# Second layer norm statistics moved from VectorE to ScalarE and GpSimd, router bias folded into the PSUM accumulation, and the routing schedule shifted

A Trainium2 kernel in raw Bass, reviewed for correctness before it was run.

## The reference

~~~python
import numpy as np
import jax
import jax.numpy as jnp
def _softmax(x, axis=-1):
    return jax.nn.softmax(x, axis=axis)
def _gelu(x):
    return jax.nn.gelu(x, approximate=True)
def _silu(x):
    return jax.nn.silu(x)
def _sigmoid(x):
    return jax.nn.sigmoid(x)
def _layernorm(x, axis=-1, eps=1e-05):
    m = jnp.mean(x, axis=axis, keepdims=True)
    v = jnp.var(x, axis=axis, keepdims=True)
    return (x - m) / jnp.sqrt(v + eps)
def _scatter_add(tgt, idx, src, axis=0):
    return tgt.at[idx].add(src)
def _segment_sum(src, seg, n):
    return jax.ops.segment_sum(src, seg, n)
kernel_name = 'mk_adj_ffn_d1_adj_r2_d3022d'
def setup_inputs(seed: int=0):
    np.random.seed(seed)
    _w = jnp.asarray
    def _rec_inputs():
        import jax
        import jax.numpy as jnp
        _gk = jax.random.key(seed)
        x = -0.0005207 + 1.001 * jax.random.normal(jax.random.fold_in(_gk, 1), (2048, 128), jnp.float32)
        _w = (1.0 + jnp.arange(2048, dtype=jnp.float32)) ** (-0.5)
        _w = _w / _w.mean()
        _pij = jnp.clip(0.00195312 * _w[:, None] * _w[None, :], 0.0, 1.0)
        _a = jax.random.uniform(jax.random.fold_in(_gk, 2), (2048, 2048)) < _pij
        adj = _a.astype(jnp.int32)
        return (x, adj)
    x, adj = _rec_inputs()
    def _L0_gnn_setup():
        import jax, jax.numpy as jnp
        import numpy as np
        N = 4096
        D_IN = 128
        D_OUT = 128
        NEG_INF = -9000000000000000.0
        key = jax.random.key(seed)
        k1, k2, k3, k4 = jax.random.split(key, 4)
        node_features = jax.random.normal(k1, (N, D_IN), dtype=jnp.float32)
        adjacency_matrix = jax.random.randint(k2, (N, N), 0, 2, dtype=jnp.int32)
        W = jax.random.normal(k3, (D_OUT, D_IN), dtype=jnp.float32) / np.sqrt(D_IN)
        b_W = jnp.zeros((D_OUT,), dtype=jnp.float32)
        a_vec = jax.random.normal(k4, (2 * D_OUT,), dtype=jnp.float32) / np.sqrt(2 * D_OUT)
        b_a = jnp.zeros((1,), dtype=jnp.float32)
        return {'node_features': node_features, 'adjacency_matrix': adjacency_matrix, 'W': W, 'b_W': b_W, 'a_vec': a_vec, 'b_a': b_a}
    _L0_gnn_all = _L0_gnn_setup()
    _L0_gnn_in = {k: v for k, v in _L0_gnn_all.items() if k in ('W', 'b_W', 'a_vec', 'b_a')}
    del _L0_gnn_all
    def _L0_ffn_setup():
        import jax, jax.numpy as jnp
        import numpy as np
        D_IN, D_HID, D_OUT = (128, 256, 128)
        N_EXPERTS, TOP_K = (64, 2)
        B, S = (8, 2048)
        key = jax.random.key(seed)
        ks = jax.random.split(key, 8)
        scale_in = 1.0 / np.sqrt(D_IN)
        scale_hid = 1.0 / np.sqrt(D_HID)
        return {'x': jax.random.normal(ks[0], (B, S, D_IN), dtype=jnp.float32), 'Wr': jax.random.uniform(ks[1], (D_IN, N_EXPERTS), jnp.float32, -scale_in, scale_in), 'br': jax.random.uniform(ks[2], (N_EXPERTS,), jnp.float32, -scale_in, scale_in), 'W1': jax.random.uniform(ks[3], (N_EXPERTS, D_IN, D_HID), jnp.float32, -scale_in, scale_in), 'b1': jax.random.uniform(ks[4], (N_EXPERTS, D_HID), jnp.float32, -scale_in, scale_in), 'W2': jax.random.uniform(ks[5], (N_EXPERTS, D_HID, D_OUT), jnp.float32, -scale_hid, scale_hid), 'b2': jax.random.uniform(ks[6], (N_EXPERTS, D_OUT), jnp.float32, -scale_hid, scale_hid)}
    _L0_ffn_all = _L0_ffn_setup()
    _L0_ffn_in = {k: v for k, v in _L0_ffn_all.items() if k in ('Wr', 'br', 'W1', 'b1', 'W2', 'b2')}
    del _L0_ffn_all
    return {'x': x, 'adj': adj, 'L0_gnn_W': _L0_gnn_in['W'], 'L0_gnn_b_W': _L0_gnn_in['b_W'], 'L0_gnn_a_vec': _L0_gnn_in['a_vec'], 'L0_gnn_b_a': _L0_gnn_in['b_a'], 'L0_ffn_Wr': _L0_ffn_in['Wr'], 'L0_ffn_br': _L0_ffn_in['br'], 'L0_ffn_W1': _L0_ffn_in['W1'], 'L0_ffn_b1': _L0_ffn_in['b1'], 'L0_ffn_W2': _L0_ffn_in['W2'], 'L0_ffn_b2': _L0_ffn_in['b2']}
def reference(x, adj, L0_gnn_W, L0_gnn_b_W, L0_gnn_a_vec, L0_gnn_b_a, L0_ffn_Wr, L0_ffn_br, L0_ffn_W1, L0_ffn_b1, L0_ffn_W2, L0_ffn_b2):
    import jax
    import jax.numpy as jnp
    def _L0_gnn_ref(node_features, adjacency_matrix, W, b_W, a_vec, b_a):
        import jax, jax.numpy as jnp
        import numpy as np
        N = 4096
        D_IN = 128
        D_OUT = 128
        NEG_INF = -9000000000000000.0
        h = node_features @ W.T + b_W
        a1, a2 = (a_vec[:D_OUT], a_vec[D_OUT:])
        e = (h @ a1)[:, None] + (h @ a2)[None, :] + b_a[0]
        e = jnp.where(e > 0, e, 0.2 * e)
        scores = jnp.where(adjacency_matrix > 0, e, jnp.float32(NEG_INF))
        attention = jax.nn.softmax(scores, axis=1)
        h_prime = attention @ h
        return h_prime
    def _L0_ffn_ref(x, Wr, br, W1, b1, W2, b2):
        import jax, jax.numpy as jnp
        import numpy as np
        D_IN, D_HID, D_OUT = (128, 256, 128)
        N_EXPERTS, TOP_K = (64, 2)
        B, S = (8, 2048)
        Bx, Sx, D = x.shape
        xf = x.reshape(-1, D)
        T = xf.shape[0]
        E = Wr.shape[1]
        logits = xf @ Wr + br
        topk_logits, topk_idx = jax.lax.top_k(logits, TOP_K)
        gates = jax.nn.softmax(topk_logits, axis=1)
        combine = jnp.zeros((T, E), xf.dtype).at[jnp.arange(T)[:, None], topk_idx].add(gates)
        out = jnp.zeros((T, W2.shape[-1]), xf.dtype)
        for e in range(E):
            h = jax.nn.relu(xf @ W1[e] + b1[e])
            y = h @ W2[e] + b2[e]
            out = out + combine[:, e:e + 1] * y
        return out.reshape(Bx, Sx, -1)
    x = x + _L0_gnn_ref(_layernorm(x, axis=-1), adj, L0_gnn_W, L0_gnn_b_W, L0_gnn_a_vec, L0_gnn_b_a)
    x = x + _L0_ffn_ref(_layernorm(x, axis=-1)[None], L0_ffn_Wr, L0_ffn_br, L0_ffn_W1, L0_ffn_b1, L0_ffn_W2, L0_ffn_b2)[0]
    return x
_drawn_inputs = setup_inputs
def setup_inputs(seed=0):
    import zlib
    import numpy as np
    out = dict(_drawn_inputs(seed))
    spreads = {'L0_gnn_b_W': (0.0, 0.1)}
    factors = {'L0_ffn_b1': 4.594}
    for name, (base, spread) in spreads.items():
        noise = np.random.default_rng([zlib.crc32(name.encode()), seed]).standard_normal(out[name].shape)
        drawn = base * np.exp(spread * noise) if base else spread * noise
        out[name] = jnp.asarray(drawn.astype(out[name].dtype))
    for name, factor in factors.items():
        out[name] = (out[name] * factor).astype(out[name].dtype)
    return out
~~~

## The kernel before

This version passed the check below.

Parts that the change does not touch are left out, as marked.

~~~python
from contextlib import ExitStack
import concourse.bass as bass
from concourse import mybir
def build(nc, x, adj, weights, biases, w1, b1, w2, b2, out):
    F32, BF16, I32, U32 = mybir.dt.float32, mybir.dt.bfloat16, mybir.dt.int32, mybir.dt.uint32
    ALU, ACT = mybir.AluOpType, mybir.ActivationFunctionType
    AX = mybir.AxisListType
    P = 128
    N, D = x.shape
    T = N // P
    E = b2.shape[0]
    HID = w2.shape[2] * P
    HB = HID // P
    TOPK = 2
    GRP = 4
    START = [0, 4, 8, 10, 12, 14, 15, T]
    NG = len(START) - 1
    SIZE = [START[q + 1] - START[q] for q in range(NG)]
    SLOT = [0, GRP, 0, 2, GRP, GRP + 2, GRP + 3]
    COUNTED = 2
    LAST = [START[q + 1] - 1 for q in range(NG)]
    PLACED = [(0, 0, 8), (0, 1, 9), (0, 2, 10), (0, 3, 11), (1, 4, 12), (1, 5, 13), (1, 6, 13), (1, 7, 14), (2, 8, 15)]
    LNS = [(t, t + 2) for t in range(0, T - 2, 2)] + [(T - 2, T - 1), (T - 1, T)]
    CB = 4
    ROW = D + 2
    ID_COL, GATE_COL = D, D + 1
    NB = TOPK * N // P + 1
    NG2 = (NB + 1) // 2
    STRIDE = N + 2
    DUMP = TOPK * N
    PAIRS = NB + E - 1
    UH, UY, UG = 4, 2, 8
    UW, RING, LATE = 4, 48, 4
    PACK = 4
    WORDS = -(-PAIRS // PACK)
    TAB = PACK * WORDS
    assert TOPK * E == P and TAB <= P and NB <= 64 and E <= 64
    EPS = 1e-5
    SLOPE = 0.2
    PENALTY = 2.0 ** 53
    HIGHEST = 3.0e38
    MAGIC = 1.5 * 2.0 ** 23
    ROUND = (P - 1) / (2.0 * P)
    AHEAD = 3
    ctx = ExitStack()
    with ctx:
        def sb(name, shape, dt=F32):
            return ctx.enter_context(nc.sbuf_tensor(name, shape, dt))
        def sem(name):
            return ctx.enter_context(nc.semaphore(name))
        table = nc.dram_tensor("table", (E * STRIDE + TOPK * P, ROW), I32, kind="Internal").ap()
        result = nc.dram_tensor("result", (DUMP + E + TOPK * P, D), F32, kind="Internal").ap()
        HEAD = 8
        arena = sb("arena", [P, HEAD * HID + 12 * N + 2 * T])
        def carver(at):
            def carve(width, *dims):
                view = arena[:, at[0]:at[0] + width]
# ... lines 58 to 130 left out
        expo = sb("expo", [P, T])
        wts = sb("wts", [P, 2 * D + E + 4])
        w_s, wt_s, wr_s = wts[:, 0:D], wts[:, D:2 * D + 1], wts[:, 2 * D + 1:2 * D + 1 + E]
        a_s, bw_c = wts[:, 2 * D + 1 + E:2 * D + 3 + E], wts[:, 2 * D + 3 + E:2 * D + 4 + E]
        a_sum = sb("a_sum", [P, 1])
        bss = sb("bss", [P, D + 1 + E])
        hbias, br_s = bss[:, 0:D + 1], bss[:, D + 1:D + 1 + E]
        b2_s = sb("b2_s", [TOPK * E, D])
        st = sb("st", [P, T, 6])
        mv = sb("mv", [P, T, 2])
        ve = sb("ve", [P, T])
        rstd = sb("rstd", [P, T])
        st2, mv2, ve2, rstd2 = st, mv, ve, rstd
        tneg = sb("tneg", [P, T])
        r8 = sb("r8", [P, T])
        c_lo = sb("c_lo", [P, T])
        rinv = sb("rinv", [P, T])
        lg = sb("lg", [P, GRP, E])
        top8 = sb("top8", [P, GRP, 8])
        idx8 = sb("idx8", [P, GRP, 8], U32)
        idxf = sb("idxf", [P, T, TOPK])
        hot = sb("hot", [P, TOPK, 2 * GRP, E])
        both = sb("both", [P, 2 * GRP, E], BF16)
        cnt = sb("cnt", [P, COUNTED + 1, E], BF16)
        cnt_t = sb("cnt_t", [P, 2, E], BF16)
        rk = sb("rk", [P, TOPK, GRP, E])
        rank = sb("rank", [P, TOPK, GRP])
        pos = sb("pos", [P, T, TOPK], I32)
        gd = sb("gd", [P, GRP])
        ge = sb("ge", [P, GRP])
        gs = sb("gs", [P, GRP])
        gate = sb("gate", [P, TOPK, T])
        nm2 = sb("nm2", [P, T])
        bank = [ctx.enter_context(nc.psum_tensor(f"bank{i}", [P, 512], F32)) for i in range(8)]
        OB, M0, M1 = bank[4:6], bank[6], bank[7]
        LB, RB = [M0] * (NG - 1) + [bank[1]], [M1] * (NG - 1) + [bank[2]]
# ... lines 167 to 202 left out
        s_pen = sem("s_pen")
        s_z = sem("s_z")
        s_s8 = sem("s_s8")
        s_rv = sem("s_rv")
        s_lo = sem("s_lo")
        s_low = sem("s_low")
        s_lk = sem("s_lk")
        s_pt = sem("s_pt")
        s_ea = sem("s_ea")
        s_o = sem("s_o")
        s_ri = sem("s_ri")
        s_x1 = sem("s_x1")
        s_st2 = sem("s_st2")
        s_mv2 = sem("s_mv2")
        s_ve2 = sem("s_ve2")
        s_rstd2 = sem("s_rstd2")
        s_row = sem("s_row")
        s_x2t = sem("s_x2t")
        s_x2s = sem("s_x2s")
        s_lgp = sem("s_lgp")
        s_lg = sem("s_lg")
        s_dve = sem("s_dve")
        s_gd = sem("s_gd")
        s_ge = sem("s_ge")
        s_gate = sem("s_gate")
        s_both = sem("s_both")
# ... lines 229 to 291 left out
        def _(sp):
            xt = x.rearrange("(p t) d -> p t d", p=P)
            for c in range(4):
                sp.dma_start(xs[:, 4 * c:4 * c + 4, :], xt[:, 4 * c:4 * c + 4, :]).then_inc(d_x[c], 16)
            for k in range(TOPK):
                sp.dma_start(b2_s[k * E:(k + 1) * E, :], b2).then_inc(d_bias, 16)
# ... lines 298 to 323 left out
            for c in range(4):
                sp.wait_ge(s_f2, c + 1)
                sp.dma_start(ot[:, 4 * c:4 * c + 4, :], xs[:, 4 * c:4 * c + 4, :]).then_inc(d_out, 16)
            sp.wait_ge(d_out, 64)
        @block.gpsimd
        def _(pool):
            def link(ins, n=[0]):
                n[0] += 1
                ins.then_inc(s_pl, 1)
# ... lines 333 to 348 left out
            pool.iota(ids[:, :, :], pattern=[[1, T], [N, TOPK]], base=0, channel_multiplier=T)
            link(pool.iota(pidx_i[:, :], pattern=[[1, 1]], base=0, channel_multiplier=1))
            pool.tensor_copy(iota_p[:, :], iota_i[:, :])
            pool.tensor_copy(pidx[:, :], pidx_i[:, :])
# ... lines 353 to 355 left out
            for c in range(4):
                pool.wait_ge(s_stat, c + 1)
                ct = slice(4 * c, 4 * c + 4)
                pool.tensor_tensor(rstd[:, ct], ve[:, ct], expo[:, ct], ALU.pow).then_inc(s_rstd, 1)
                pool.wait_ge(s_rstd, c + 1)
                pool.tensor_tensor(nm2[:, ct], nm2[:, ct], rstd[:, ct], ALU.mult).then_inc(s_nm, 1)
                if c == 0:
                    load(1)
            load(2)
            load(3)
            def rstd_of(i):
                t0, t1 = LNS[i]
                pool.wait_ge(s_ve2, i + 1)
                pool.tensor_tensor(rstd2[:, t0:t1], ve2[:, t0:t1], expo[:, t0:t1], ALU.pow).then_inc(s_rstd2, 1)
                pool.wait_ge(s_rstd2, i + 1)
                pool.tensor_tensor(nm2[:, t0:t1], nm2[:, t0:t1], rstd2[:, t0:t1], ALU.mult).then_inc(s_nm2, 1)
            def counts(q):
                pool.wait_ge(s_both, q + 1)
                b = both[:, kept(q), :]
                acc = cnt[:, q, :]
                for g in range(SIZE[q] - 1):
                    link(pool.tensor_tensor(cnt_t[:, g % 2, :], acc, b[:, g, :], ALU.add))
                    acc = cnt_t[:, g % 2, :]
                pool.tensor_tensor(cnt[:, q + 1, :], acc, b[:, SIZE[q] - 1, :], ALU.add).then_inc(s_cnt, 1)
            def place(q, t):
                pool.wait_ge(s_pos, q + 1)
                for k in range(TOPK):
                    pool.indirect_dma_start(table[:, :], bass.IndirectOffsetOnAxis(pos[:, t, k:k + 1], 0),
                                            rows_out[:, t, k, :].bitcast(I32), None).then_inc(d_put, 16)
            load(4)
            pool.tensor_copy(before_f[0:E, :], before[0:E, 0:E])
            pool.tensor_copy(upto_f[0:E, :], upto[0:E, 0:E])
            pool.tensor_scalar(upto_h[0:E, :], upto[0:E, 0:E], 0.5, None, ALU.mult)
            pool.tensor_scalar(part[:, :], iota_p[0:E, :], -1.0 / P, ROUND, ALU.mult, ALU.add)
            pool.tensor_scalar(first_row[:, :], pidx[0:E, :], float(STRIDE), -0.5, ALU.mult, ALU.add)
            pool.memset(turn_e[:, :], -1.0)
            pool.iota(steps_i[:, 0:TAB], pattern=[[1, TAB]], base=int(MAGIC), channel_multiplier=-1)
            pool.iota(steps_i[:, TAB:TAB + NB], pattern=[[1, NB]], base=int(MAGIC), channel_multiplier=0)
            link(pool.iota(steps_i[:, TAB + NB:TAB + NB + NG2], pattern=[[P, NG2]], base=0, channel_multiplier=1))
            pool.affine_select(out=turn_e[:, :], in_=turn_e[:, :], compare_op=ALU.not_equal, fill=RING - 1.0,
                               base=1 - RING, pattern=[[1, 1]], channel_multiplier=1)
            pool.tensor_copy(steps[:, :], steps_i[:, :]).then_inc(s_tri, 1)
            pool.wait_ge(s_tri, 1)
            for s in range(T):
                if s + 5 < T:
                    load(s + 5)
                if s >= 4 and s % 2 == 0:
                    rstd_of(s // 2 - 2)
                for q in range(COUNTED):
                    if s == LAST[q] + 4:
                        counts(q)
                for q, t, at in PLACED:
                    if s == at:
                        place(q, t)
            rstd_of(6)
            place(2, 9)
            rstd_of(7)
            for t in (10, 11):
                place(3, t)
            rstd_of(8)
            for q in range(4, NG):
                for t in range(START[q], START[q + 1]):
                    place(q, t)
            pool.wait_ge(s_rows, 1)
            pool.wait_ge(s_pad, 1)
            pool.indirect_dma_start(table[:, :], bass.IndirectOffsetOnAxis(pad_at[:, 0:1], 0),
                                    padrow[0:E, 0, :].bitcast(I32), None).then_inc(d_put, 16)
            pool.wait_ge(s_gidx, 1)
            pool.wait_ge(d_tail, 16)
# ... lines 425 to 434 left out
            for b in range(NB):
# ... lines 436 to 439 left out
                else:
                    pairs_through = pool.value_load(rtab[:, b:b + 1], min_val=1, max_val=PAIRS)
                    pool.wait_ge(e_acc, pairs_through)
                    pool.nop(nofuse=True)
                    pool.tensor_scalar(y_all[:, b, :], y_all[:, b, :], slot_gate[:, b:b + 1], None, ALU.mult).then_inc(e_gated, 1)
                    pool.wait_ge(e_gated, b + 1)
                pool.indirect_dma_start(result[:, :], bass.IndirectOffsetOnAxis(slot_id[:, b:b + 1], 0),
                                        y_all[:, b, :], None).then_inc(e_put, 16)
        @block.scalar
        def _(act):
            act.dma_start(wts[:, :], weights).then_inc(d_wts, 16)
            act.dma_start(bss[:, :], biases.to_broadcast([P, D + 1 + E])).then_inc(d_bss, 16)
            act.wait_ge(d_wts, 16)
            act.activation(a2rep[:, :], a_s[:, 1:2].to_broadcast([P, P]), ACT.Copy)
            act.activation(bwrep[:, :], bw_c[:, 0:1].to_broadcast([P, P]), ACT.Copy)
            act.activation(a_sum[:, :], a_s[:, 0:1], ACT.Identity, bias=a_s[:, 1:2]).then_inc(s_prep, 1)
            def scale(c):
                act.wait_ge(s_nm, c + 1)
                for t in range(4 * c, 4 * c + 4):
                    ins = act.activation(xh[:, t, :], xs[:, t, :], ACT.Identity, bias=nm2[:, t:t + 1], scale=rstd[:, t:t + 1])
                ins.then_inc(s_norm, 1)
            def trow_evac(b):
                act.wait_ge(s_tr, b + 1)
                act.activation(trow[:, 512 * b:512 * b + 512], bank[b][:, :], ACT.Copy, scale=-1.0).then_inc(s_trs, 1)
            scale(0)
            act.wait_ge(s_wa, 1)
            act.wait_ge(d_bss, 16)
            act.activation(a2w[:, :], bank[4][:, 0:P], ACT.Copy)
            act.activation(wt_s[:, D:D + 1], bank[5][:, 0:1], ACT.Copy)
            act.activation(hbias[:, D:D + 1], bank[6][:, 0:1], ACT.Identity, bias=hbias[:, D:D + 1]).then_inc(s_was, 1)
            act.wait_ge(s_was, 1)
            act.activation(lift[:, :], hbias[:, D:D + 1], ACT.Copy, scale=1.0 - SLOPE).then_inc(s_lift, 1)
            scale(1)
            scale(2)
# ... lines 474 to 479 left out
            def h_evac(c):
                act.wait_ge(s_h, c + 1)
                act.activation(h[:, 2 * c:2 * c + 2, 0:D + 1],
                               bank[4 + c % 4][:, 0:2 * (D + 1)].rearrange("p (t d) -> p t d", t=2), ACT.Copy).then_inc(s_hs, 1)
            def slope(t0, t1):
                act.wait_ge(s_hs, t1 // 2)
                act.activation(s8[:, t0:t1], h[:, t0:t1, D], ACT.Identity, bias=lift[:, 0:1], scale=1.0 - SLOPE).then_inc(s_s8, 1)
            h_evac(0)
            h_evac(1)
# ... lines 489 to 492 left out
            def scores(t):
# ... lines 494 to 496 left out
                    slope(4, T)
                if t in (0, 4):
                    act.wait_ge(s_s8, 1 + t // 4)
                act.wait_ge(s_z, t + 1)
                act.activation(r8[:, t:t + 1], tneg[:, t:t + 1], ACT.Relu, bias=s8[:, t:t + 1], scale=SLOPE - 1.0).then_inc(s_rv, 1)
                act.wait_ge(s_rv, t + 1)
                act.activation(c_lo[:, t:t + 1], tneg[:, t:t + 1], ACT.Identity, bias=r8[:, t:t + 1], scale=-SLOPE).then_inc(s_lo, 1)
                act.wait_ge(s_lo, t + 1)
                act.activation(low(t), z_r[:, t % 3, :], ACT.Identity, bias=c_lo[:, t:t + 1], scale=SLOPE).then_inc(s_low, 1)
            def evac(t):
                for b in range(4):
                    for q in range(NG):
                        if b == 2 and t == LAST[q] + 2:
                            route_a(q)
                    act.wait_ge(s_pt, 4 * t + b + 1)
                    if t >= 2:
                        act.wait_ge(s_o, t - 1)
                    act.activation(pt_r[:, t % 2, CB * b:CB * b + CB, :].rearrange("p c i -> p (c i)"),
                                   bank[b][:, :], ACT.Exp, scale=-1.0).then_inc(s_ea, 1)
            def norm(t):
                act.wait_ge(s_nm2, t // 2 + 1 if t < T - 1 else T // 2 + 1)
                act.activation(rows_out[:, t, :, 0:D],
                               xs[:, t, :].rearrange("p (k d) -> p k d", k=1).to_broadcast([P, TOPK, D]),
                               ACT.Identity, bias=nm2[:, t:t + 1], scale=rstd2[:, t:t + 1]).then_inc(s_row, 1)
            def route_a(q):
                act.wait_ge(s_x2t, q + 1)
                n = SIZE[q] * P
                act.activation(x2T[:, 0:n], LB[q][:, 0:n], ACT.Copy).then_inc(s_x2s, 1)
            def route_b(q):
                n = SIZE[q]
                act.wait_ge(s_gd, q + 1)
                act.activation(ge[:, 0:n], gd[:, 0:n], ACT.Exp).then_inc(s_ge, 1)
            for s in range(T):
                scores(s)
                if s == 1:
                    act.wait_ge(s_rows, 1)
                    act.dma_start(table[E * STRIDE:E * STRIDE + TOPK * P, :].rearrange("(p j) w -> p (j w)", j=TOPK),
                                  padrow[:, 1:1 + TOPK, :].rearrange("p j w -> p (j w)").bitcast(I32)).then_inc(d_tail, 16)
                if s >= 4 and s % 2 == 0:
                    norm(s - 4)
                    norm(s - 3)
                if s >= 1:
                    evac(s - 1)
                for q in range(NG):
                    if s == LAST[q] + 4:
                        route_b(q)
            norm(T - 4)
            norm(T - 3)
            evac(T - 1)
            norm(T - 2)
            route_a(5)
            route_b(4)
            norm(T - 1)
            route_b(5)
            route_a(6)
            route_b(6)
            for b0, b1_ in ((0, 16), (16, NB)):
                act.activation(y_all[:, b0:b1_, :],
                               ident[:, :].rearrange("p (b d) -> p b d", b=1).to_broadcast([P, b1_ - b0, D]), ACT.Copy, scale=0.0).then_inc(s_zero, 1)
            act.wait_ge(s_tp, 6)
            act.activation(b1p[:, :, :], b1_at.rearrange("p (b i) -> p b i", b=HB), ACT.Copy).then_inc(s_b1, 1)
            def x_evac(g):
                act.wait_ge(e_xt, g + 1)
                act.activation(xT_all[:, 2 * P * g:2 * P * g + 2 * P].rearrange("p (h j i) -> p h j i", h=2, j=2),
                               xp(g).rearrange("p (j h i) -> p h j i", h=2, j=2), ACT.Copy).then_inc(e_xts, 1)
            def relu(p):
                act.wait_ge(e_h, p + 1)
                act.activation(hT[:, p % UH, 0, :], hp(p, 0), ACT.Relu, bias=b1p[:, 0, p:p + 1]).then_inc(e_ha, 1)
            def fetch(p):
                if RING <= p < E and (p - RING) % LATE == 0:
                    act.wait_ge(d_late1[(p - RING) // LATE], 16)
                if p >= UW:
# ... lines 569 to 589 left out
        def _(dve):
            chain = [0]
            def link(ins):
                chain[0] += 1
                ins.then_inc(s_dve, 1)
                dve.wait_ge(s_dve, chain[0])
            def stats(c):
# ... lines 597 to 603 left out
                dve.tensor_scalar(nm2[:, 4 * c:4 * c + 4], mv[:, 4 * c:4 * c + 4, 0], -1.0, None, ALU.mult)
                dve.tensor_scalar(ve[:, 4 * c:4 * c + 4], mv[:, 4 * c:4 * c + 4, 1], EPS, None, ALU.add).then_inc(s_stat, 1)
            def xT_evac(b):
                dve.wait_ge(s_xT, b + 1)
# ... lines 608 to 632 left out
            def penalty(t):
                dve.wait_ge(d_adj[t % 4], 16 * (t // 4 + 1))
                if t >= 2:
                    dve.wait_ge(s_z, t - 1)
                dve.tensor_scalar(pen[:, t % 2, :], adj_r[:, t % 4, :], 0, PENALTY, ALU.is_le, ALU.mult).then_inc(s_pen, 1)
            def scores(t):
                if t == 0:
# ... lines 640 to 642 left out
                dve.wait_ge(s_pen, t + 1)
                dve.tensor_tensor_reduce(out=z_r[:, t % 3, :], in0=pen[:, t % 2, :], in1=trow[:, :], scale=1.0,
                                         scalar=HIGHEST, op0=ALU.add, op1=ALU.min, accum_out=tneg[:, t:t + 1]).then_inc(s_z, 1)
            def leaky(t):
                dve.wait_ge(s_low, t + 1)
                z = z_r[:, t % 3, :]
                dve.scalar_tensor_tensor(z, z, tneg[:, t:t + 1], low(t), ALU.subtract, ALU.min).then_inc(s_lk, 1)
            def residual(t):
                dve.wait_ge(s_o, t + 1)
                dve.reciprocal(rinv[:, t:t + 1], OB[t % 2][:, D + 1:D + 2]).then_inc(s_ri, 1)
                dve.wait_ge(s_ri, t + 1)
                if t == 0:
                    dve.wait_ge(s_lifted, 1)
                dve.scalar_tensor_tensor(xs[:, t, :], OB[t % 2][:, 0:D], rinv[:, t:t + 1], xs[:, t, :],
                                         ALU.mult, ALU.add).then_inc(s_x1, 1)
                dve.wait_ge(s_x1, t + 1)
                dve.bn_stats(st2[:, t, :], xs[:, t, :]).then_inc(s_st2, 1)
                dve.wait_ge(s_st2, t + 1)
                dve.bn_aggr(mv2[:, t, :], st2[:, t, :]).then_inc(s_mv2, 1)
                for i, (t0, t1) in enumerate(LNS):
                    if t == t1 - 1:
                        dve.wait_ge(s_mv2, t1)
                        dve.tensor_scalar(nm2[:, t0:t1], mv2[:, t0:t1, 0], -1.0, None, ALU.mult)
                        dve.tensor_scalar(ve2[:, t0:t1], mv2[:, t0:t1, 1], EPS, None, ALU.add).then_inc(s_ve2, 1)
            def top2(q):
                n = SIZE[q]
                dve.wait_ge(s_lgp, q + 1)
                dve.tensor_tensor(lg[:, 0:n, :], LB[q][:, 0:n * E].rearrange("p (g e) -> p g e", g=n),
                                  br_s[:, :].rearrange("p (g e) -> p g e", g=1).to_broadcast([P, n, E]), ALU.add).then_inc(s_lg, 1)
                dve.wait_ge(s_lg, q + 1)
                for g in range(n):
                    ins = dve.max(top8[:, g, :], lg[:, g, :])
                link(ins)
                dve.tensor_tensor(gd[:, 0:n], top8[:, 0:n, 1], top8[:, 0:n, 0], ALU.subtract).then_inc(s_gd, 1)
                for g in range(n):
                    ins = dve.max_index(idx8[:, g, :], top8[:, g, :], lg[:, g, :])
                link(ins)
                rows = slice(START[q], START[q + 1])
                link(dve.tensor_copy(idxf[:, rows, :], idx8[:, 0:n, 0:TOPK]))
                if q >= COUNTED:
                    dve.wait_ge(s_cnt, min(q // 2, COUNTED))
                link(dve.tensor_tensor(hot[:, :, kept(q), :],
                                       iota_e[:, :].rearrange("p (k g e) -> p k g e", k=1, g=1).to_broadcast([P, TOPK, n, E]),
                                       idxf[:, rows, :].rearrange("p g (k e) -> p k g e", e=1).to_broadcast([P, TOPK, n, E]), ALU.is_equal))
                dve.tensor_tensor(both[:, kept(q), :], hot[:, 0, kept(q), :], hot[:, 1, kept(q), :], ALU.add).then_inc(s_both, 1)
            def place(q):
                n = SIZE[q]
                rows = slice(START[q], START[q + 1])
                dve.wait_ge(s_ge, q + 1)
                link(dve.tensor_scalar(gs[:, 0:n], ge[:, 0:n], 1.0, None, ALU.add))
                link(dve.reciprocal(gate[:, 0, rows], gs[:, 0:n]))
                dve.tensor_tensor(gate[:, 1, rows], ge[:, 0:n], gate[:, 0, rows], ALU.mult).then_inc(s_gate, 1)
                dve.wait_ge(s_rk, q + 1)
                link(dve.tensor_tensor(rk[:, :, 0:n, :],
                                       RB[q][:, 0:n * E].rearrange("p (k g e) -> p k g e", k=1, g=n).to_broadcast([P, TOPK, n, E]),
                                       hot[:, :, kept(q), :], ALU.mult))
# ... lines 699 to 701 left out
                dve.scalar_tensor_tensor(pos[:, rows, :].rearrange("p g k -> p k g"), idxf[:, rows, :].rearrange("p g k -> p k g"), float(STRIDE),
                                         rank[:, :, 0:n], ALU.mult, ALU.add).then_inc(s_pos, 1)
            def base(q):
                dve.wait_ge(s_b2, q + 1)
                xq = xs[:, 4 * q:4 * q + 4, :].rearrange("p g d -> p (g d)")
                dve.tensor_tensor(xq, xq, bank[q][:, :], ALU.add).then_inc(s_base, 1)
            xT_evac(0)
            penalty(0)
# ... lines 710 to 718 left out
            for c in range(4):
                xc = xs[:, 4 * c:4 * c + 4, :]
                ins = dve.tensor_tensor(xc, xc, hbias[:, 0:D].rearrange("p (t d) -> p t d", t=1).to_broadcast([P, 4, D]), ALU.add)
            ins.then_inc(s_lifted, 1)
            scores(0)
            for s in range(1, T):
                scores(s)
                if s + 1 < T:
                    penalty(s + 1)
                if s >= 3:
                    residual(s - 3)
                leaky(s - 1)
                if s == T - 1:
                    residual(T - 3)
                for q in range(NG):
                    if s == LAST[q] + 4:
                        top2(q)
                    if s == LAST[q] + 5:
                        place(q)
            leaky(T - 1)
            place(3)
            residual(T - 2)
            top2(4)
            residual(T - 1)
            place(4)
            top2(5)
            place(5)
            top2(6)
            place(6)
            c_e, side_e, w_e = (num[:, k:k + 1] for k in range(3))
# ... lines 749 to 751 left out
            dve.wait_ge(s_tp, 1)
            dve.tensor_scalar(halves[:, :], M0[0:E, 0:1], 0.5, MAGIC, ALU.mult, ALU.add).then_inc(s_half, 1)
            dve.tensor_scalar(pad_at[:, :], M0[0:E, 0:1], first_row[:, :], None, ALU.add).then_inc(s_pad, 1)
            dve.wait_ge(s_half, 1)
            dve.tensor_scalar(edge[0:E, :], halves[:, :], MAGIC, 2.0 / P, ALU.subtract, ALU.mult).then_inc(s_edge, 1)
            dve.tensor_scalar(c_e, halves[:, :], 2.0, -2.0 * MAGIC, ALU.mult, ALU.add)
            dve.tensor_scalar(side_e, halves[:, :], 2.0, P - 2.0 * MAGIC, ALU.mult, ALU.add)
            dve.tensor_scalar(w_e, halves[:, :], -1.0, MAGIC + STRIDE // 2, ALU.mult, ALU.add).then_inc(s_num, 1)
            dve.wait_ge(s_tp, 2)
            dve.tensor_scalar(mark[:, :], ends, MAGIC, None, ALU.add).then_inc(s_mark, 1)
            dve.wait_ge(s_mark, 1)
            dve.wait_ge(s_num, 1)
# ... lines 764 to 767 left out
            dve.wait_ge(s_frac, 1)
            dve.tensor_scalar(in_block, part[:, :], frac[:, :], None, ALU.is_le).then_inc(s_where, 1)
            dve.tensor_scalar(r_blk[0:E, :], pair_of, last_e, None, ALU.is_gt)
            dve.tensor_scalar(r_slot[:, :], pair_of, last_e, turn_e[:, :], ALU.is_gt, ALU.mult).then_inc(s_step, 1)
            dve.wait_ge(s_step, 1)
            dve.tensor_scalar(r_lo[0:E, :], pair_of, last_e, side_e, ALU.is_gt, ALU.mult)
            dve.tensor_scalar(r_hi[0:E, :], pair_of, first_e, c_e, ALU.is_ge, ALU.mult)
            dve.scalar_tensor_tensor(r_hot[:, :], pair_of, first_e, r_blk[0:E, :], ALU.is_ge, ALU.subtract).then_inc(s_step, 1)
            dve.wait_ge(s_tp, 3)
            dve.tensor_tensor(gidx, M1[:, 0:NG2], slot_at, ALU.add).then_inc(s_gidx, 1)
            dve.scalar_tensor_tensor(rtab, iota_b[0:1, :], 1.0, M1[0:1, P:P + NB], ALU.add, ALU.add)
            dve.wait_ge(s_tp, 4)
            dve.tensor_copy(words, coded.rearrange("p (k i) -> p k i", k=2)).then_inc(s_tab, 1)
            dve.wait_ge(s_tp, 5)
            lo, hi = (sides[:, k * P:k * P + TAB] for k in range(2))
            dve.tensor_scalar(above, lo, sidx[:, :], None, ALU.is_le).then_inc(s_above, 1)
            dve.wait_ge(s_above, 1)
            dve.scalar_tensor_tensor(mask, hi, sidx[:, :], above, ALU.is_gt, ALU.mult).then_inc(s_mask, 1)
            dve.wait_ge(s_mask, 1)
            def relu(p):
                dve.wait_ge(e_h, p + 1)
                dve.tensor_scalar(hT[:, p % UH, 1, :], hp(p, 1), b1p[:, 1, p:p + 1], 0.0, ALU.add, ALU.max).then_inc(e_hb, 1)
            def gather(p, b):
                dve.wait_ge(e_y, p + 1)
                if p:
                    dve.wait_ge(e_acc, p)
                y = y_all[:, bass.ds(b, 1), :].rearrange("p b d -> p (b d)")
                dve.scalar_tensor_tensor(y, yp(p), mask[:, p:p + 1], y, ALU.mult, ALU.add).then_inc(e_acc, 1)
            dve.wait_ge(s_zero, 2)
            dve.wait_ge(s_tab, 1)
# ... lines 798 to 821 left out
            dve.wait_ge(e_acc, PAIRS)
            dve.tensor_scalar(y_all[:, NB - 1, :], y_all[:, NB - 1, :], slot_gate[:, NB - 1:NB], None, ALU.mult).then_inc(e_last, 1)
            for q in range(4):
                base(q)
            dve.wait_ge(s_base, 4)
            for c in range(2):
                dve.wait_ge(d_z[c], 16)
                ct = slice(8 * c, 8 * c + 8)
                dve.tensor_tensor(xs[:, ct, :], zl[:, 0, ct, :], xs[:, ct, :], ALU.add).then_inc(s_f1, 1)
            for c in range(4):
                dve.wait_ge(d_z[2 + c], 16)
                dve.wait_ge(s_f1, c // 2 + 1)
                ct = slice(4 * c, 4 * c + 4)
                dve.tensor_tensor(xs[:, ct, :], zl[:, 1, ct, :], xs[:, ct, :], ALU.add).then_inc(s_f2, 1)
        @block.tensor
        def _(pe):
            pe.wait_ge(s_prep, 1)
            pe.matmul(bank[4][:, 0:P], w_s[:, :], a2rep[:, :], start=True, stop=True)
            pe.matmul(bank[5][:, 0:1], w_s[:, :], a_s[:, 0:1], start=True, stop=True)
            pe.matmul(bank[6][:, 0:1], bwrep[:, :], a_sum[:, :], start=True, stop=True).then_inc(s_wa, 1)
            pe.wait_ge(s_const, 1)
            def turn_x(b):
# ... lines 844 to 855 left out
            def scores_row(b):
                xT_ready(b)
                pe.matmul(bank[b][:, :], a2w[:, :], xhT[:, 512 * b:512 * b + 512], start=True, stop=True).then_inc(s_tr, 1)
            def project(b):
                xT_ready(b)
# ... lines 861 to 879 left out
            def turn(t):
                pe.wait_ge(s_lk, t + 1)
                for b in range(4):
                    if t == 0:
                        pe.wait_ge(s_trs, b + 1)
                    else:
                        pe.wait_ge(s_ea, 4 * (t - 1) + b + 1)
                    for c in range(CB):
                        j = CB * b + c
                        ins = pe.transpose(bank[b][:, P * c:P * c + P], z_r[:, t % 3, P * j:P * j + P], ident[:, :])
                    ins.then_inc(s_pt, 1)
            def attend(t):
                if t >= 2:
                    pe.wait_ge(s_x1, t - 1)
                for q in range(NG):
                    if t == LAST[q] + 2:
                        route_a(q)
                for j in range(T):
                    b = j // CB
                    for q in range(NG):
                        if j == T // 4 and t == LAST[q] + 2:
                            route_b(q)
                    if j % CB == 0:
                        pe.wait_ge(s_ea, 4 * t + b + 1)
                    ins = pe.matmul(OB[t % 2][:, 0:D + 2], pt_r[:, t % 2, j, :], h[:, j, :], start=(j == 0), stop=(j == T - 1))
                ins.then_inc(s_o, 1)
            def route_a(q):
                pe.wait_ge(s_row, START[q + 1])
                if q == NG - 1:
                    pe.wait_ge(s_ea, 4 * T)
                elif q >= 1:
                    pe.wait_ge(s_lg, q)
                for g in range(SIZE[q]):
                    ins = pe.transpose(LB[q][:, P * g:P * g + P], rows_out[:, START[q] + g, 0, 0:D], ident[:, :])
                ins.then_inc(s_x2t, 1)
            def route_b(q):
                pe.wait_ge(s_x2s, q + 1)
                for g in range(SIZE[q]):
                    ins = pe.matmul(LB[q][:, E * g:E * g + E], x2T[:, P * g:P * g + P], wr_s[:, :], start=True, stop=True)
                ins.then_inc(s_lgp, 1)
            def earlier(q):
                c = min(q, COUNTED)
                return [cnt[:, c, :]] + [both[:, SLOT[p] + j, :] for p in range(c, q) for j in range(SIZE[p])]
            def route_c(q):
                pe.wait_ge(s_both, q + 1)
                if q >= 1:
                    pe.wait_ge(s_cnt, min(q, COUNTED))
                    if q < NG - 1:
                        pe.wait_ge(s_pos, q)
                for g in range(SIZE[q]):
                    rows = [(before, both[:, SLOT[q] + g, :])]
                    rows += [(ones, c) for c in earlier(q)]
                    rows += [(ones, both[:, SLOT[q] + j, :]) for j in range(g)]
                    for n, (lt, r) in enumerate(rows):
                        ins = pe.matmul(RB[q][:, E * g:E * g + E], lt[:, :], r, start=(n == 0), stop=(n == len(rows) - 1))
                ins.then_inc(s_rk, 1)
            for s in range(T):
                turn(s)
                attend(s)
                for q in range(NG):
                    if s == LAST[q] + 3:
                        route_c(q)
            route_a(5)
            route_c(4)
            route_b(5)
            route_a(6)
            route_b(6)
            route_c(5)
            route_c(6)
            pe.wait_ge(s_set, 1)
            pe.wait_ge(s_rows, 1)
            total = earlier(NG)
            for n, c in enumerate(total):
                pe.matmul(M0[0:E, 0:1], c, ones[:, 0:1], start=(n == 0), stop=False)
            pe.matmul(M0[0:E, 0:1], ones_f[0:1, 0:E], half[:, :], start=False, stop=True).then_inc(s_tp, 1)
            pe.wait_ge(s_tri, 1)
            pe.wait_ge(s_edge, 1)
            pe.matmul(ends[:, 0:1], before_f[:, :], edge[:, :], start=True, stop=True)
            pe.matmul(ends[:, 1:2], upto_f[:, :], edge[:, :], start=True, stop=True)
            pe.matmul(ends[:, 2:3], upto_h[:, :], edge[:, :], start=True, stop=True).then_inc(s_tp, 1)
            pe.wait_ge(s_where, 1)
            pe.matmul(M1[:, 0:NG2], ones_f[:, :], w_later, start=True, stop=False)
            pe.matmul(M1[:, 0:NG2], in_block, w_here, start=False, stop=True)
            pe.matmul(M1[0:1, P:P + NB], ones_f[0:E - 1, 0:1], w_done[0:E - 1, :], start=True, stop=True).then_inc(s_tp, 1)
            pe.wait_ge(s_step, 1)
            for j in range(PACK):
# ... lines 966 to 973 left out
            pe.matmul(sides[:, P:P + TAB], side[:, :], r_hi[:, :], start=True, stop=False)
            pe.matmul(sides[:, P:P + TAB], wide[:, :], r_blk[0:E, :], start=False, stop=True).then_inc(s_tp, 1)
            for b in range(HB):
                ins = pe.matmul(b1_at[:, b * TAB:(b + 1) * TAB], b1_s[:, b * P:(b + 1) * P], r_hot[:, :], start=True, stop=True)
# ... lines 978 to 1035 left out
def kernel(**inputs):
# ... lines 1037 to 1056 left out
    aps = [nc.dram_tensor(f"in_{k}", v.shape, mybir.dt.from_np(v.dtype), kind="ExternalInput").ap() for k, v in arrays.items()]
    out = nc.dram_tensor("out", a["x"].shape, mybir.dt.float32, kind="ExternalOutput").ap()
# ... lines 1059 to 1062 left out
~~~

## The change

The change takes work off VectorE inside the attention loop. The residual instruction also sums its row into `total`, ScalarE gets the squared deviation with one `Square` pass that accumulates into `spread`, and GpSimd turns both into the mean and the reciprocal deviation. The router bias enters PSUM through a one-row matmul, so the top-2 search reads the logits straight from PSUM and the `lg` copy goes away. Norms, routing and placement of the first three groups run one trip later, to match the longer chain.

~~~diff
--- before.py
+++ after.py
@@ -18,9 +18,11 @@
     SIZE = [START[q + 1] - START[q] for q in range(NG)]
     SLOT = [0, GRP, 0, 2, GRP, GRP + 2, GRP + 3]
     COUNTED = 2
     LAST = [START[q + 1] - 1 for q in range(NG)]
-    PLACED = [(0, 0, 8), (0, 1, 9), (0, 2, 10), (0, 3, 11), (1, 4, 12), (1, 5, 13), (1, 6, 13), (1, 7, 14), (2, 8, 15)]
+    PLACED = [(0, 0, 9), (0, 1, 10), (0, 2, 11), (0, 3, 12), (1, 4, 13), (1, 5, 14), (1, 6, 14), (1, 7, 15), (2, 8, 15)]
+    NORMED = [(5 + 2 * i, 2 * i) for i in range(5)] + [(14, 10)]
+    LATER = [LAST[q] + 1 if q < 3 else LAST[q] for q in range(NG)]
     LNS = [(t, t + 2) for t in range(0, T - 2, 2)] + [(T - 2, T - 1), (T - 1, T)]
     CB = 4
     ROW = D + 2
     ID_COL, GATE_COL = D, D + 1
@@ -139,14 +141,16 @@
         st = sb("st", [P, T, 6])
         mv = sb("mv", [P, T, 2])
         ve = sb("ve", [P, T])
         rstd = sb("rstd", [P, T])
-        st2, mv2, ve2, rstd2 = st, mv, ve, rstd
+        ve2, rstd2 = ve, rstd
+        total = sb("total", [P, T])
+        spread = sb("spread", [P, T])
+        off = sb("off", [P, D])
         tneg = sb("tneg", [P, T])
         r8 = sb("r8", [P, T])
         c_lo = sb("c_lo", [P, T])
         rinv = sb("rinv", [P, T])
-        lg = sb("lg", [P, GRP, E])
         top8 = sb("top8", [P, GRP, 8])
         idx8 = sb("idx8", [P, GRP, 8], U32)
         idxf = sb("idxf", [P, T, TOPK])
         hot = sb("hot", [P, TOPK, 2 * GRP, E])
@@ -211,10 +215,9 @@
         s_ea = sem("s_ea")
         s_o = sem("s_o")
         s_ri = sem("s_ri")
         s_x1 = sem("s_x1")
-        s_st2 = sem("s_st2")
-        s_mv2 = sem("s_mv2")
+        s_spread = sem("s_spread")
         s_ve2 = sem("s_ve2")
         s_rstd2 = sem("s_rstd2")
         s_row = sem("s_row")
         s_x2t = sem("s_x2t")
@@ -364,8 +367,11 @@
             load(2)
             load(3)
             def rstd_of(i):
                 t0, t1 = LNS[i]
+                pool.wait_ge(s_spread, t1)
+                pool.tensor_scalar(nm2[:, t0:t1], total[:, t0:t1], -1.0 / D, None, ALU.mult)
+                pool.tensor_scalar(ve2[:, t0:t1], spread[:, t0:t1], 1.0 / D ** 3, EPS, ALU.mult, ALU.add).then_inc(s_ve2, 1)
                 pool.wait_ge(s_ve2, i + 1)
                 pool.tensor_tensor(rstd2[:, t0:t1], ve2[:, t0:t1], expo[:, t0:t1], ALU.pow).then_inc(s_rstd2, 1)
                 pool.wait_ge(s_rstd2, i + 1)
                 pool.tensor_tensor(nm2[:, t0:t1], nm2[:, t0:t1], rstd2[:, t0:t1], ALU.mult).then_inc(s_nm2, 1)
@@ -401,9 +407,9 @@
                     load(s + 5)
                 if s >= 4 and s % 2 == 0:
                     rstd_of(s // 2 - 2)
                 for q in range(COUNTED):
-                    if s == LAST[q] + 4:
+                    if s == LATER[q] + 4:
                         counts(q)
                 for q, t, at in PLACED:
                     if s == at:
                         place(q, t)
@@ -505,15 +511,23 @@
                 act.activation(low(t), z_r[:, t % 3, :], ACT.Identity, bias=c_lo[:, t:t + 1], scale=SLOPE).then_inc(s_low, 1)
             def evac(t):
                 for b in range(4):
                     for q in range(NG):
-                        if b == 2 and t == LAST[q] + 2:
+                        if b == 2 and t == LATER[q] + 2:
                             route_a(q)
+                    if t >= T - 2 and b == 2:
+                        deviation(t - 1 if t < T - 1 else T - 2)
                     act.wait_ge(s_pt, 4 * t + b + 1)
                     if t >= 2:
                         act.wait_ge(s_o, t - 1)
                     act.activation(pt_r[:, t % 2, CB * b:CB * b + CB, :].rearrange("p c i -> p (c i)"),
                                    bank[b][:, :], ACT.Exp, scale=-1.0).then_inc(s_ea, 1)
+            def deviation(t):
+                act.wait_ge(s_x1, t + 1)
+                if t:
+                    act.wait_ge(s_spread, t)
+                act.activation(off[:, :], xs[:, t, :], ACT.Square, bias=total[:, t:t + 1], scale=-float(D),
+                               accum_out=spread[:, t:t + 1]).then_inc(s_spread, 1)
             def norm(t):
                 act.wait_ge(s_nm2, t // 2 + 1 if t < T - 1 else T // 2 + 1)
                 act.activation(rows_out[:, t, :, 0:D],
                                xs[:, t, :].rearrange("p (k d) -> p k d", k=1).to_broadcast([P, TOPK, D]),
@@ -531,22 +545,26 @@
                 if s == 1:
                     act.wait_ge(s_rows, 1)
                     act.dma_start(table[E * STRIDE:E * STRIDE + TOPK * P, :].rearrange("(p j) w -> p (j w)", j=TOPK),
                                   padrow[:, 1:1 + TOPK, :].rearrange("p j w -> p (j w)").bitcast(I32)).then_inc(d_tail, 16)
-                if s >= 4 and s % 2 == 0:
-                    norm(s - 4)
-                    norm(s - 3)
+                if s >= 3:
+                    deviation(s - 3)
+                for at, t in NORMED:
+                    if s == at:
+                        norm(t)
+                        norm(t + 1)
                 if s >= 1:
                     evac(s - 1)
                 for q in range(NG):
-                    if s == LAST[q] + 4:
+                    if s == LATER[q] + 4:
                         route_b(q)
             norm(T - 4)
             norm(T - 3)
             evac(T - 1)
             norm(T - 2)
             route_a(5)
             route_b(4)
+            deviation(T - 1)
             norm(T - 1)
             route_b(5)
             route_a(6)
             route_b(6)
@@ -653,31 +671,20 @@
                 dve.wait_ge(s_ri, t + 1)
                 if t == 0:
                     dve.wait_ge(s_lifted, 1)
                 dve.scalar_tensor_tensor(xs[:, t, :], OB[t % 2][:, 0:D], rinv[:, t:t + 1], xs[:, t, :],
-                                         ALU.mult, ALU.add).then_inc(s_x1, 1)
-                dve.wait_ge(s_x1, t + 1)
-                dve.bn_stats(st2[:, t, :], xs[:, t, :]).then_inc(s_st2, 1)
-                dve.wait_ge(s_st2, t + 1)
-                dve.bn_aggr(mv2[:, t, :], st2[:, t, :]).then_inc(s_mv2, 1)
-                for i, (t0, t1) in enumerate(LNS):
-                    if t == t1 - 1:
-                        dve.wait_ge(s_mv2, t1)
-                        dve.tensor_scalar(nm2[:, t0:t1], mv2[:, t0:t1, 0], -1.0, None, ALU.mult)
-                        dve.tensor_scalar(ve2[:, t0:t1], mv2[:, t0:t1, 1], EPS, None, ALU.add).then_inc(s_ve2, 1)
+                                         ALU.mult, ALU.add, accum_out=total[:, t:t + 1]).then_inc(s_x1, 1)
             def top2(q):
                 n = SIZE[q]
                 dve.wait_ge(s_lgp, q + 1)
-                dve.tensor_tensor(lg[:, 0:n, :], LB[q][:, 0:n * E].rearrange("p (g e) -> p g e", g=n),
-                                  br_s[:, :].rearrange("p (g e) -> p g e", g=1).to_broadcast([P, n, E]), ALU.add).then_inc(s_lg, 1)
-                dve.wait_ge(s_lg, q + 1)
                 for g in range(n):
-                    ins = dve.max(top8[:, g, :], lg[:, g, :])
+                    ins = dve.max(top8[:, g, :], LB[q][:, E * g:E * g + E])
                 link(ins)
                 dve.tensor_tensor(gd[:, 0:n], top8[:, 0:n, 1], top8[:, 0:n, 0], ALU.subtract).then_inc(s_gd, 1)
                 for g in range(n):
-                    ins = dve.max_index(idx8[:, g, :], top8[:, g, :], lg[:, g, :])
-                link(ins)
+                    ins = dve.max_index(idx8[:, g, :], top8[:, g, :], LB[q][:, E * g:E * g + E])
+                ins.then_inc(s_lg, 1)
+                dve.wait_ge(s_lg, q + 1)
                 rows = slice(START[q], START[q + 1])
                 link(dve.tensor_copy(idxf[:, rows, :], idx8[:, 0:n, 0:TOPK]))
                 if q >= COUNTED:
                     dve.wait_ge(s_cnt, min(q // 2, COUNTED))
@@ -730,11 +737,11 @@
                 leaky(s - 1)
                 if s == T - 1:
                     residual(T - 3)
                 for q in range(NG):
-                    if s == LAST[q] + 4:
+                    if s == LATER[q] + 4:
                         top2(q)
-                    if s == LAST[q] + 5:
+                    if s == LATER[q] + 5:
                         place(q)
             leaky(T - 1)
             place(3)
             residual(T - 2)
@@ -891,14 +898,14 @@
             def attend(t):
                 if t >= 2:
                     pe.wait_ge(s_x1, t - 1)
                 for q in range(NG):
-                    if t == LAST[q] + 2:
+                    if t == LATER[q] + 2:
                         route_a(q)
                 for j in range(T):
                     b = j // CB
                     for q in range(NG):
-                        if j == T // 4 and t == LAST[q] + 2:
+                        if j == T // 4 and t == LATER[q] + 2:
                             route_b(q)
                     if j % CB == 0:
                         pe.wait_ge(s_ea, 4 * t + b + 1)
                     ins = pe.matmul(OB[t % 2][:, 0:D + 2], pt_r[:, t % 2, j, :], h[:, j, :], start=(j == 0), stop=(j == T - 1))
@@ -913,10 +920,13 @@
                     ins = pe.transpose(LB[q][:, P * g:P * g + P], rows_out[:, START[q] + g, 0, 0:D], ident[:, :])
                 ins.then_inc(s_x2t, 1)
             def route_b(q):
                 pe.wait_ge(s_x2s, q + 1)
-                for g in range(SIZE[q]):
-                    ins = pe.matmul(LB[q][:, E * g:E * g + E], x2T[:, P * g:P * g + P], wr_s[:, :], start=True, stop=True)
+                n = SIZE[q]
+                pe.matmul(LB[q][:, 0:n * E].rearrange("p (g e) -> p g e", g=n), ones_f[0:1, :],
+                          br_s[0:1, :].rearrange("p (g e) -> p g e", g=1).to_broadcast([1, n, E]), start=True, stop=False)
+                for g in range(n):
+                    ins = pe.matmul(LB[q][:, E * g:E * g + E], x2T[:, P * g:P * g + P], wr_s[:, :], start=False, stop=g == n - 1)
                 ins.then_inc(s_lgp, 1)
             def earlier(q):
                 c = min(q, COUNTED)
                 return [cnt[:, c, :]] + [both[:, SLOT[p] + j, :] for p in range(c, q) for j in range(SIZE[p])]
@@ -936,9 +946,9 @@
             for s in range(T):
                 turn(s)
                 attend(s)
                 for q in range(NG):
-                    if s == LAST[q] + 3:
+                    if s == LATER[q] + 3:
                         route_c(q)
             route_a(5)
             route_c(4)
             route_b(5)
@@ -947,10 +957,9 @@
             route_c(5)
             route_c(6)
             pe.wait_ge(s_set, 1)
             pe.wait_ge(s_rows, 1)
-            total = earlier(NG)
-            for n, c in enumerate(total):
+            for n, c in enumerate(earlier(NG)):
                 pe.matmul(M0[0:E, 0:1], c, ones[:, 0:1], start=(n == 0), stop=False)
             pe.matmul(M0[0:E, 0:1], ones_f[0:1, 0:E], half[:, :], start=False, stop=True).then_inc(s_tp, 1)
             pe.wait_ge(s_tri, 1)
             pe.wait_ge(s_edge, 1)
~~~

## The check

The check is the build for the chip, then a run in the instruction-level simulator with its race detector on. The run must end, and the outputs must be finite and agree with the reference within bounds. The ways it can end:

A. it passes
B. a data race: two accesses to the same memory (SBUF, PSUM or DRAM) that nothing orders, a PSUM bank conflict among them
C. a semaphore race: a wait that different increments can meet, or an increment or clear that is not ordered with a wait and can change what the wait sees
D. deadlock or hang: instructions wait on each other for ever, whether the build finds the cycle, the simulator stops, or the run times out
E. NaN or inf turns up in an output or on the way
F. wrong values: finite, but they differ from the reference by more than the check allows
G. a read of memory that was never written or still holds another tile's data, or an access out of bounds
H. the build refuses the kernel: no space, an operand or instruction that the hardware rules do not allow, or a check of the builder such as low-precision accumulation
I. the chip stops the program with an error

## The review, before the run

**Statistics.** `Square` with `scale=-float(D)` and `bias=total` gives (total − 128x)². Its sum is D³·var, and `1.0 / D ** 3` undoes that. `nm2 = -total/D` is the negated mean. There is no cancellation and no overflow. The residual's accumulator is a sum.

**Order of the statistics.**
- `total[t]` and `xs[t]` go DVE to ACT under `s_x1 >= t+1`, then ACT to GpSimd under `s_spread >= t1`.
- `off` is rewritten only after `s_spread >= t`.
- GpSimd's new writes to `nm2` and `ve2` follow ACT's phase-one reads through `s_spread`. The `nm2` write precedes the `ve2` write that is waited on. Existing code already relies on this in-order completion.
- Deviations run 0..12 at s=3..15, 13 in `evac(14)`, 14 in `evac(15)` and 15 in the tail. That is sixteen increments in order, against a largest wait of 16.

**Deadlock.** `LATER` is [4,8,10,11,13,14,15].
- PE `route_a` falls at t=6, 10, 12, 13, 15 and needs `s_row` of 4, 8, 10, 12, 14.
- The norms that supply these run at ACT steps 7, 11, 13, 14 and in the tail. Each comes before the `evac(t)` that the same attend needs.
- The tightest spot is ACT step 14. `deviation(11)` releases `rstd_of(5)` at GpSimd step 14, which releases `norm(10)`.
- GpSimd reaches that step after `place(1,4)`. This needs DVE `place(1)` at step 13, hence ACT step 12 and PE step 11. No edge leads back.
- `route_a(3)` in `attend(13)` waits for `s_lg >= 3`. `top2(2)` at DVE step 14 supplies it after `leaky(13)`, and its logits come from `attend(12)`.
- At DVE step 15, `place(2)` precedes `top2(3)`, so `gd` and `ge` are free.
- GpSimd's `place(2,8)` waits for that `place(2)`, and `rstd_of(6)` then serves `norm(12)`.
- The tail closes: `deviation(14)`, `norm(14)`, `route_a(5)`, `residual(15)`, `deviation(15)`, `norm(15)`, `route_a(6)`.

**PSUM logits.**
- The bias matmul has `start=True` over all `n*E` columns (at most 256), and the later ones have `start=False` on sub-columns. The Trainium skill's PSUM page says a first matmul clears the bank's bits and sets those it writes, so the later ones add.
- The matmul with the last `stop` writes only the final group's columns. That flag has no effect on hardware, but a strict group check could object.
- `s_lg` now fires after the last `max_index`, so `route_a(q+1)` cannot overwrite M0 during a read.
- The later M0 totals follow `s_both >= 7`. Bank 1 is likewise read before `s_both`.

**Reuse.** `top8` and `idx8` are protected by `s_lg` and the linked copy. Slots 0..3 of `both` wait for `s_cnt >= 1` and `s_rk >= 1`. `x2T` is rewritten only after PE has passed the previous `route_b`. The tile counts for `place` still total sixteen.

**Space and shapes.** `lg` (1 KiB per partition) goes, and about 640 bytes arrive. The K=1 operands both start at partition 0, and the broadcast is [1, n, 64].

**Least trust.** `route_b` now reads `ones_f[0:1, :]` from trip 6. The only earlier uses stand after `pe.wait_ge(s_set, 1)`, and the code that fills it is not shown. If it is filled before the loop by DVE, ACT or GpSimd, then `s_lk`, `s_ea` or `s_row` (through `s_nm2`) already orders it. If it is filled after the loop, this is a race or an unwritten read. Constants such as `before_f` and `steps` are made before the loop, so an early fill is likely. `br_s` was waited for by ACT under `d_bss` long before.

**Numerics.** Adding the bias first moves logits by rounding only, so a flipped top-2 pick is unlikely.

Chances: A 74%, B 7%, C 1%, D 4%, E 1%, F 4%, G 4%, H 4%, I 1%.

Forecast: A

## The result

The version passed the check. It also gave the right result on a Trainium2 chip.

## An earlier try

An earlier version of this change failed with a data race:

~~~text
RaceCondition: Single-core race (core 0)
WRITE(off) without proper synchronization with prior op WRITE(off) which is Activation instruction #173, but this WRITE is only synchronized with Activation instructions through #171.
Prior Instruction I-1371 : ACT Activation wait:S[s_x1]>=13 out=[dt.float32@off_set:[[128, 128], [1, 128]], dt.float32@spread_set+12:[[16, 128], [1, 1]]] in=[dt.float32@xs_set+1536:[[2048, 128], [1, 128]], dt.float32@total_set+12:[[16, 128], [1, 1]], -128, 0] func=ActivationFunctionType.Square  update:S[s_spread]++1
Current Instruction I-1379 : ACT Activation wait:S[s_x1]>=14 out=[dt.float32@off_set:[[128, 128], [1, 128]], dt.float32@spread_set+13:[[16, 128], [1, 1]]] in=[dt.float32@xs_set+1664:[[2048, 128], [1, 128]], dt.float32@total_set+13:[[16, 128], [1, 1]], -128, 0] func=ActivationFunctionType.Square  update:S[s_spread]++1
~~~

From that version to this one:

~~~diff
--- before.py
+++ after.py
@@ -517,18 +517,20 @@
                     if t >= T - 2 and b == 2:
                         deviation(t - 1 if t < T - 1 else T - 2)
                     act.wait_ge(s_pt, 4 * t + b + 1)
                     if t >= 2:
                         act.wait_ge(s_o, t - 1)
                     act.activation(pt_r[:, t % 2, CB * b:CB * b + CB, :].rearrange("p c i -> p (c i)"),
                                    bank[b][:, :], ACT.Exp, scale=-1.0).then_inc(s_ea, 1)
             def deviation(t):
                 act.wait_ge(s_x1, t + 1)
+                if t:
+                    act.wait_ge(s_spread, t)
                 act.activation(off[:, :], xs[:, t, :], ACT.Square, bias=total[:, t:t + 1], scale=-float(D),
                                accum_out=spread[:, t:t + 1]).then_inc(s_spread, 1)
             def norm(t):
                 act.wait_ge(s_nm2, t // 2 + 1 if t < T - 1 else T // 2 + 1)
                 act.activation(rows_out[:, t, :, 0:D],
                                xs[:, t, :].rearrange("p (k d) -> p k d", k=1).to_broadcast([P, TOPK, D]),
                                ACT.Identity, bias=nm2[:, t:t + 1], scale=rstd2[:, t:t + 1]).then_inc(s_row, 1)
             def route_a(q):
                 act.wait_ge(s_x2t, q + 1)
~~~

## Which parts matter

Each of these was run through the same check:

- the change without its part at lines 900 to 952 (from `if j == T // 4 and t == LAST[q] + 2:`) of the kernel before: deadlocked ("DeadlockException: Deadlock detected! / simulate(): machine quiescent with 60 timeline(s) still parked — deadlock: /   core 0 I-1187: parked on SemWait { wait: SyncWait { sync_type: semaphore, id: 154, ant_name: Some("s_pt"), wait_mode: sem_ge_imm, wait_value: Some(25), wait_reg: None }, receive_overhead_ns: 4 }")

## Why

**The scratch tile `off`.** Every `Square` in `deviation(t)` writes all of `off[:, :]`, though only `spread` is wanted. The earlier try lacked the wait on `s_spread` and raced.

The two instructions can be counted out. `wait:S[s_x1]>=13` with output `spread_set+12` is `deviation(12)`. `S[s_x1]>=14` with `spread_set+13` is `deviation(13)`. The first is called on ACT step 15 as `deviation(s - 3)`. The second is called in `evac(14)` at `b == 2`.

The pairs from 0 and 1 up to 11 and 12 have `scores(s + 1)` between them. Its waits on `s_rv` and `s_lo` are for ACT instructions issued after the earlier `Square`. Between calls 12 and 13 there is no such wait. The last ACT self-wait is `act.wait_ge(s_lo, t + 1)` in `scores(15)`. It covers `c_lo`, and `low` then comes between that and `deviation(12)`. That fits "only synchronized with Activation instructions through #171" against #173.

Later pairs pass through `norm`, whose `s_nm2` wait depends on `s_spread`. The added `act.wait_ge(s_spread, t)` closes every pair. It is the whole difference from the failing try.

**The shifted schedule.** PE and ACT must move together. Without lines 900 to 952, PE ran `route_a(0)` in `attend(6)` but `route_b(0)` in `attend(5)`, since `LAST[0] + 2` is 5 and `LATER[0] + 2` is 6.
- PE order is `attend(5)` with its wait `s_x2s >= 1`, then `turn(6)`, then `attend(6)` with `route_a(0)`.
- ACT order in `evac(6)` is `s_pt >= 25` at `b = 0`, then `route_a(0)` at `b == 2`, which raises `s_x2s`.
- PE waits for ACT's later copy, and ACT waits for PE's later `turn(6)`. The report's parked `s_pt` value 25 is 4*6 + 0 + 1.

**Norms before the trips that need them.** PE's `route_a(3)` in `attend(13)` waits for `s_row >= 12`. `NORMED` puts `norm(10)` and `norm(11)` on ACT step 14, before `evac(13)`. On step 15 they would stand after ACT's own `route_a(3)`, which waits for PE, and the two would lock (not run).

In the tail, `norm(12)` needs `s_spread >= 14`. `deviation(13)` in `evac(14)` comes before it and makes that count. The calls make sixteen increments, matching the largest wait.

**Logits read in PSUM.** `max` and `max_index` now read `LB[q]` itself. `s_lg` therefore fires on the last `max_index`, and PE's `pe.wait_ge(s_lg, q)` keeps the next transposes off M0. If it still fired before `max_index`, the bank could be overwritten during a read (not run).

**The bias sum.** One matmul with `start=True` covers all `n * E` columns, and the token matmuls add with `start=False`. The Trainium skill's PSUM page says the first clears the bank's bits and sets those it writes. With `start=True` on the token matmuls the bias would be overwritten (not run).

**Numbers.** The accumulated square is D³ times the population variance. D³ is 2²¹, so `1.0 / D ** 3` scales exactly.

**Not settled.** No run isolates the bias sum, the moved `s_lg` or the statistics: the one part left out holds the bias sum but deadlocks first, and the other two were not left out in any run shown. The line that fills `ones_f` is left out, so the pass shows no fault in its read in `route_b` but not what orders it.

## On a chip

A simulator pass leaves open whether the chip's accumulate bits and its accumulator outputs behave as simulated; the skill's PSUM page says that one group's first matmul clearing another group's bits gives wrong numbers and no error. Here the version also gave the right result on a Trainium2 chip, which closes that for the run made. Nothing shown gives its speed.

## The review in hindsight

The forecast was right. Its deciding steps were "`off` is rewritten only after `s_spread >= t`" and the trip-by-trip placing of `route_a`, the norms and `evac`. The first names exactly the wait whose absence made the earlier try race. The second covers the area where leaving a part out deadlocked.

The review gave the scratch tile one short clause, without saying that most pairs are already ordered by other waits and that the pair 12 and 13 is the bare one. The place it trusted least, `ones_f[0:1, :]`, turned out harmless. Its filling line is left out, so the doubt was fair.

## What to carry to other kernels

When an instruction is kept only for its accumulator, its full-size output is still a write, so a shared scratch tile needs a wait between uses even on one engine. Check the pairs at the loop's end separately, because a wait inside the loop body may order all the others by accident. When a stage is moved to another trip, list each engine's code order around the new waits, and move together the halves that would otherwise lock.
